# A change to a kernel

A Trainium2 kernel in raw Bass. Each change is traced through the code before it is run; then its result is given, and at the end why.

## The inputs

From the reference program:

~~~python
kernel_name = 'mk_conv_seq_d4_conv_nhwc256_r2_772e75'
~~~

The reference program's inputs, by name, type and shape:

~~~text
x: float32 [2, 32, 32, 128]
L0_conv_qkv_w: float32 [128, 384]
L0_conv_qkv_b: float32 [384]
L0_conv_rpb: float32 [8, 13, 13]
L0_conv_proj_w: float32 [128, 128]
L0_conv_proj_b: float32 [128]
L0_conv_g1_w: float32 [128, 32]
L0_conv_g1_b: float32 [32]
L0_conv_g2_w: float32 [32, 1]
L0_conv_g2_b: float32 [1]
L0_conv_ln_g: float32 [128]
L0_conv_ln_b: float32 [128]
L1_conv_kernel: float32 [3, 3, 128]
L2_conv_Wq: float32 [128, 128]
L2_conv_bq: float32 [128]
L2_conv_Wk: float32 [128, 128]
L2_conv_bk: float32 [128]
L2_conv_Wv: float32 [128, 128]
L2_conv_bv: float32 [128]
L2_conv_gamma: float32 [1]
L3_conv_afno_w1: float32 [2, 16, 8, 64]
L3_conv_afno_b1: float32 [2, 16, 64]
L3_conv_afno_w2: float32 [2, 16, 64, 8]
L3_conv_afno_b2: float32 [2, 16, 8]
L3_conv_wq: float32 [128, 128]
L3_conv_bq: float32 [128]
L3_conv_wk: float32 [128, 128]
L3_conv_bk: float32 [128]
L3_conv_wv: float32 [128, 128]
L3_conv_bv: float32 [128]
L3_conv_lnk_g: float32 [8, 16]
L3_conv_lnk_b: float32 [8, 16]
L3_conv_lnv_g: float32 [8, 16]
L3_conv_lnv_b: float32 [8, 16]
L3_conv_wo: float32 [128, 128]
L3_conv_bo: float32 [128]
L3_conv_w_up: float32 [1024, 128]
L3_conv_b_up: float32 [1024]
L3_conv_w_down: float32 [128, 1024]
L3_conv_b_down: float32 [128]
L3_conv_n1_g: float32 [128]
L3_conv_n1_b: float32 [128]
L3_conv_n2_g: float32 [128]
L3_conv_n2_b: float32 [128]
L3_conv_n3_g: float32 [128]
L3_conv_n3_b: float32 [128]
~~~

## The kernel

This version passes the check below. Parts that the changes do not touch are left out, as marked.

~~~python
from contextlib import ExitStack
import numpy as np
import concourse.bass as bass
from concourse import mybir
F32 = mybir.dt.float32
BF16 = mybir.dt.bfloat16
F32R = mybir.dt.float32r
ALU = mybir.AluOpType
ACT = mybir.ActivationFunctionType
AXIS = mybir.AxisListType
C = 128
IMG, H, W = 2, 32, 32
TOK = H * W
T = IMG * TOK
TILE = 512
NT = T // TILE
NH, HD = 8, 16
HG = 4
NG = NH // HG
NB = IMG * NG
K = 7
NCH = TOK // 128
NEG = -float(2 ** 100)
RMOD = 16
R_SPLIT = 6 * HD
# ... lines 26 to 29 left out
Q_PARTS = (0, 0, 0, 1, 1, 2)
K_PARTS = (0, 1, 2, 0, 1, 0)
PART_RUNS = ((0, 3), (3, 5), (5, 6))
QROWS = 4
KWIN = 10
CROWS, CCOLS = 8, 16
QWIN_R, QWIN_C = 14, 20
NB_AF, BS, EXPF = 16, 8, 8
PE_TAPS = (1, 3, 4, 5, 7)
DVE_TAPS = (0, 2, 6, 8)
HALF = C // 2
KX = W // 2 + 1
NF = KX * IMG * H
DH_G = 16
FF = 8 * C // 128
def window(n):
    return np.clip(np.arange(n) - K // 2, 0, n - K)
def key_rows(qb):
    s = window(H)
    return int(s[QROWS * qb]), int(s[QROWS * qb + QROWS - 1]) + K
def query_rows(rb):
    s = window(H)
    hit = [i for i in range(H) if s[i] < CROWS * (rb + 1) and s[i] + K > CROWS * rb]
    return hit[0], hit[-1] + 1
def query_cols(half):
    return (0, QWIN_C) if half == 0 else (W - QWIN_C, W)
def key_order():
    return np.arange(TOK).reshape(H, W // CCOLS, CCOLS).transpose(1, 0, 2).reshape(-1)
def kx_order():
    return [0, W // 2] + list(range(1, W // 2))
def shape_constants():
# ... lines 61 to 87 left out
    for f in range(W):
        kx = (0, W // 2)[f] if f < 2 else f // 2
        im = f >= 2 and f % 2
        ang = 2 * np.pi * kx * k / W
        f1[:, f] = n * (-np.sin(ang) if im else np.cos(ang))
# ... lines 93 to 120 left out
def place_constants():
    at, parts, n = {}, [], 0
    for name, a in shape_constants().items():
        at[name] = (n, a.shape[1])
        parts.append(a.astype(np.float32))
        n += a.shape[1]
    return at, np.ascontiguousarray(np.concatenate(parts, axis=1))
CAT, CONSTS = place_constants()
def mask_rows():
    row = np.arange(TOK) // W
    s = window(H)
    k = (row[key_order()][None] % RMOD == np.arange(RMOD)[:, None]).astype(np.float32)
    q = np.full((RMOD, TOK), NEG, np.float32)
    for t in range(TOK):
        for r in range(s[row[t]], s[row[t]] + K):
            q[r % RMOD, t] = 0.0
    one = np.ones((2, TOK), np.float32)
    m = np.concatenate([k, one, q], axis=0)
    return np.repeat(m[:, None], HG, axis=1).astype(mybir.dt.np(BF16))
VEC = ["bq0", "bk0", "pb0", "lng0", "lnb0", "g1b", "g2b"] + [f"kc{i}" for i in range(9)] + \
      ["bq2", "bk2", "bv2", "gamma", "n1g", "n1b", "n2g", "n2b", "n3g", "n3b", "bq3", "bk3", "bv3", "bo3", "bdn",
       "lvg", "lvb"] + [f"bup{i}" for i in range(FF)] + [f"ab1_{i}" for i in range(16)] + ["ab2_0", "ab2_1", "bv0"]
VAT = {n: i for i, n in enumerate(VEC)}
# ... lines 144 to 147 left out
def places(ws):
    at, n = {}, 0
    for name, w in ws:
        at[name] = (n, w)
        n += w
    return at, n
def build(nc, io):
# ... lines 155 to 158 left out
    with ctx:
        start = {}
        def sb(name, shape, dt=F32):
            start[name] = (nc.sbuf_base + 31) // 32 * 32
            return ctx.enter_context(nc.sbuf_tensor(name, shape, dt))
        def rounded(name, region, column, shape):
            return nc.alloc_sbuf_tensor_at(name, shape, F32R, offset=start[region] + 4 * column)
        sems = {}
        def sem(name):
            if name not in sems:
                sems[name] = ctx.enter_context(nc.semaphore(name))
            return sems[name]
        ps = ctx.enter_context(nc.psum_tensor("ps", [128, 8, TILE], F32))
# ... lines 172 to 195 left out
        def cc(name):
            o, n = CAT[name]
            return cst[:, o:o + n]
        def vv(name, n=1):
            return vec[:, VAT[name]:VAT[name] + n]
        def ww(t, at, name):
            o, n = at[name]
            return t[:, o:o + n]
        ident, cen, avg, dens = cc("ident"), cc("cen"), cc("avg"), cc("den")
        TAB1 = NH * KWIN * W
        TW = 2 * QWIN_R * QWIN_C
        HT = NH // 2 * TW
        tab1 = r_tab[:, 0:TAB1].rearrange("p (n f v c) -> p n f (v c)", n=NH, f=2, c=CCOLS)
        tab2f = [rounded("tab2hi", "r_tab", TAB1, [C, NH * TW])[:, :], rounded("tab2lo", "r_prt", 0, [C, NH * TW])[:, :]]
        tab2 = [a.rearrange("p (n f u c) -> p n f (u c)", n=NH, f=2, c=QWIN_C) for a in tab2f]
        u_raw = r_p[:, 0:NH * TW]
        stk = r_stk[:, :].bitcast(BF16).rearrange("p (s a h n) -> p s a h n", s=3, a=2, h=HG)
        parts = [r[:, 0:3072].bitcast(BF16).rearrange("p (b a r n) -> p b a r n", b=2, a=2, r=3) for r in (r_prt, r_o)]
# ... lines 214 to 219 left out
        def piece(region, column):
            return region[:, column:column + TILE]
        def rec(i):
            return piece(r_stk, (8192 if i < 4 else -2048) + TILE * i)
# ... lines 224 to 227 left out
        def sqs(k, t):
            return piece(r_p, (2560, 3072, 0, 512)[t] if k == 0 else TILE * t)
        def rss(k, t):
            return piece(r_p, (3584, 4096, 1024, 1536)[t] if k == 0 else 2048 + TILE * t)
        def t1s(k, t):
            return piece(r_p, (4608, 5120, 2048, 5632)[t] if k == 0 else 4096 + TILE * t)
        def cen_bank(k, t):
            return 0 if k == 0 and t < 2 else 4 + t
        def var_bank(k, t):
            return 1 if k == 0 and t < 2 else t
        def den_bank(layer, i):
            return i % 2 if layer == 3 and i < 4 else i
        tmp = r_prt[:, 0:2048].rearrange("p (t n) -> p t n", n=TILE)
        x3n = r_o[:, 0:2048]
# ... lines 242 to 251 left out
        FT = 384
# ... lines 253 to 269 left out
        HRING, GRING, LAG = 8, 4, 4
# ... lines 271 to 276 left out
        scr = nc.dram_tensor("scr", (2, 2, 3, IMG, C, TOK), BF16, kind="Internal").ap()
        block = ctx.enter_context(nc.Block())
        def tile(t):
            return slice(t * TILE, (t + 1) * TILE)
        def mm(out, lhsT, rhs, start=True, stop=True, **kw):
            return nc.tensor.matmul(out, lhsT, rhs, start=start, stop=stop, **kw)
        seg = {}
        for rb in range(H // CROWS):
            a, b = query_rows(rb)
            seg[rb] = [(s, max(a, 16 * s), min(b, 16 * s + 16)) for s in range(2) if max(a, 16 * s) < min(b, 16 * s + 16)]
        U0 = TOK // 128 * HG + 1
        U2 = TILE // 128 * HG + 1
        LEAD0, LEAD2 = 6, 6
        NB2 = 2 * NB
        MAX_DELAY = 5
        def l2_bank(u):
            tail = u - NCH * HG * (NB2 - 1)
            return 4 + u % 3 if tail < 0 else tail % 7
        @block.sync
        def _(sp):
# ... lines 297 to 310 left out
            def load_stack(layer, b):
                img, g, s = b // NG, b % NG, b % 3
                for lo, hi in PART_RUNS:
                    n = hi - lo
                    for a in range(2):
                        rows = slice(HD * g * HG, HD * (g + 1) * HG)
                        src = scr[layer // 2, a, :, img, rows, :].rearrange("r (j h) n -> r j (h n)", h=HG)
                        first = (Q_PARTS, K_PARTS)[a][lo]
                        src = src[first:first + n] if a else src[first:first + 1].to_broadcast([n, HD, HG * TOK])
                        sp.dma_start(stk[HD * lo:HD * hi, s, a].rearrange("p h n -> p (h n)"), src).then_inc(sem(f"stk{layer}_{b}"), 16)
            def store_parts(layer, t):
                for a in range(2):
                    sp.wait_ge(sem("split"), 2 * NT * (layer // 2) + 2 * t + a + 1)
                    sp.dma_start(scr[layer // 2, a, :, t // 2].rearrange("r p n -> p r n")[:, :, tile(t % 2)],
                                 parts[t // 2][:, t % 2, a]).then_inc(sem(f"parts_out{layer}_{t}"), 16)
            def image_stored(layer, img):
                sp.wait_ge(sem(f"parts_out{layer}_{2 * img}"), 32)
                sp.wait_ge(sem(f"parts_out{layer}_{2 * img + 1}"), 32)
# ... lines 329 to 335 left out
            store_parts(0, 3)
            sp.dma_start(u_raw, io["tab2"]).then_inc(sem("in_u"), 16)
            load_stack(0, 1)
            image_stored(0, 1)
            load_stack(0, 2)
            sp.dma_start(w2[:, :], io["w2"]).then_inc(sem("in_w2"), 16)
            for b in range(NB):
                sp.wait_ge(sem("p1_taken0"), U0 * (b + 1))
                for part in range(2):
                    sp.dma_start(stk[K1_L0 + part:K1_L0 + part + 1, b % 3, 0].rearrange("p h (a n) -> p (h a) n", n=128),
# ... lines 346 to 376 left out
        def _(pe):
            def project(layer, src, keys, w, at, suffix, tiles):
                for t in tiles:
                    if layer == 0:
                        pe.wait_ge(sem(f"in_x{t}"), 16)
                        pe.wait_ge(sem("wq_scaled"), 2)
                    for a, name in enumerate(("wq", "wk")):
                        if t >= 2:
                            pe.wait_ge(sem("rem"), 2 * NT * (layer // 2) + 2 * (t - 2) + a + 1)
                        if a and layer == 0 and t % 2 == 0:
                            pe.wait_ge(sem(f"in_xK{t // 2}"), 16)
                        mm(ps[:, 4 + 2 * (t % 2) + a, :], ww(w, at, name + suffix), (src, keys)[a][:, tile(t)]).then_inc(sem("qk"), 1)
            def values(keys, w, at, suffix, bank):
                for j in range(4):
                    if bank:
                        pe.wait_ge(sem("rem"), 2 * NT + NT + j + 1)
                    for i in range(4):
                        c = 4 * j + i
                        last = mm(ps[:, bank + j, 128 * i:128 * i + 128], keys[:, 128 * c:128 * c + 128], ww(w, at, "wv" + suffix))
                    last.then_inc(sem("v"), 1)
            def denominator(layer, i):
                t, g = i // 2, i % 2
                if layer == 3 and 2 <= i < 4:
                    pe.wait_ge(sem("lnd"), i - 1)
                mm(ps[:, den_bank(layer, i), :], dens, oraw[:, 2 * (t // 2) + g, tile(t % 2)]).then_inc(sem("den"), 1)
            def heads(layer, t, wa, wb):
                pe.wait_ge(sem("og"), 2 * NT * (layer - 3) + 2 * t + 2)
                mm(ps[:, t, :], wa, og[:, 2 * t, :], stop=False)
                mm(ps[:, t, :], wb, og[:, 2 * t + 1, :], start=False).then_inc(sem("hb"), 1)
            def centre(k, t, src, ready):
                pe.wait_ge(sem(ready), t + 1)
                mm(ps[:, cen_bank(k, t), :], cen, src(t)).then_inc(sem("cen"), 1)
            def variance(k, t):
                pe.wait_ge(sem("sq"), NT * k + t + 1)
                mm(ps[:, var_bank(k, t), :], avg, sqs(k, t)).then_inc(sem("var"), 1)
            def norm(k, src, ready):
                for t in range(NT):
                    centre(k, t, src, ready)
                    if t:
                        variance(k, t - 1)
                variance(k, NT - 1)
# ... lines 418 to 424 left out
            def l0_first(i):
                b, r = i // U0, i % U0
                bank = i % 2
                if i > 1:
                    pe.wait_ge(sem("p1_taken0"), i - 1)
                if r == 0:
                    pe.wait_ge(sem(f"stk0_{b}"), 6 * 16)
                    pe.wait_ge(sem("in_mask"), 32)
                if r < U0 - 1:
                    qb, h = r // HG, r % HG
                    k0, k1 = key_rows(qb)
# ... lines 436 to 441 left out
            def l0_second(u, between):
# ... lines 443 to 448 left out
                if u % 16 == 0:
                    pe.wait_ge(sem("mrow0"), 32 * (b + 1))
                    pe.wait_ge(sem("tab2_ready"), b % NG + 1)
                if u > 1:
                    pe.wait_ge(sem("exp0"), u - 1)
# ... lines 454 to 487 left out
            def first_up_to(limit):
                nonlocal issued
                while issued < min(limit, NB * U0):
                    l0_first(issued)
                    issued += 1
            pwg = ww(w0, W0A, "pwg0"), ww(w0, W0A, "pwg1")
            def first_image(s):
                if s == 0:
                    pe.wait_ge(sem("p1_taken0"), NB * U0)
                    pe.wait_ge(sem("accev0"), NG)
                if s < 2:
# ... lines 499 to 514 left out
            for s in range(NB * NCH):
                base = U0 + LEAD0 + s * U0 // NCH
                if s == 0:
                    for t in range(NT):
                        pe.wait_ge(sem("g1r"), t + 1)
                        mm(ps[:, 4 + t, :], ww(w0, W0A, "g2w")[0:C // 4, :], g1s[:, t, :]).then_inc(sem("g2"), 1)
                    first_up_to(U0)
                    pe.wait_ge(sem("sig"), NT)
                    pe.wait_ge(sem("identr"), 1)
# ... lines 524 to 536 left out
            def convolve(t):
                img, r0 = t // 2, 16 * (t % 2)
                pe.wait_ge(sem("lnout"), 2 * (img + 1))
                for i in PE_TAPS:
                    dy, dx = i // 3, i % 3
                    last = mm(ps[:, t, :], kd[:, i, :], pad[:, img, r0 + dy:r0 + dy + 16, dx:dx + W],
                              start=i == PE_TAPS[0], stop=i == PE_TAPS[-1])
                last.then_inc(sem("conv"), 1)
            def project2(t):
                pe.wait_ge(sem("x2_ready"), t + 1)
                project(2, x2, x2, w2, W2A, "2", (t,))
# ... lines 548 to 568 left out
            def l2_first(i):
# ... lines 570 to 572 left out
                if i > 1:
                    pe.wait_ge(sem("p1_taken2"), i - 1)
                if n % 2 == 0 and r == 0:
                    pe.wait_ge(sem(f"stk2_{b}"), 6 * 16)
                if r < U2 - 1:
# ... lines 578 to 601 left out
            def l2_values(cc_):
                n, c = cc_ // NCH, cc_ % NCH
                b = n // 2
                if c == 0:
                    if n:
                        pe.wait_ge(sem("accev2"), n)
                pe.wait_ge(sem("exp2"), 4 * cc_ + 4)
                for h in range(HG):
                    last = mm(ps[32 * h:32 * h + 32, 7, :], vaug[:, b // NG * NCH + c, HG * (b % NG) + h, :],
                              pa2[:, (4 * cc_ + h) % 12, :], start=c == 0, stop=c == NCH - 1)
                last.then_inc(sem("pv2"), 1)
            issued = last_unit = 0
            for s in range(NB2 * NCH):
# ... lines 615 to 620 left out
                for h in range(HG):
                    while h != 1 and issued < upto and (issued % U2 < U2 - 1 or 4 * s + h >= last_unit + MAX_DELAY):
                        l2_first(issued)
                        issued += 1
# ... lines 625 to 655 left out
            for m in range(4):
# ... lines 657 to 661 left out
                for ro in range(2):
                    o = slice(64 * ro, 64 * ro + 64)
                    for j in range(8):
                        wgt = zt[:, (8 * img + j) * C + 64 * half:(8 * img + j) * C + 64 * half + 64]
# ... lines 666 to 674 left out
            def af_up(q):
                half, (o, n) = q // 3, ftiles[q % 3]
                for m in range(8):
                    cnt = 8 * q + m
                    if cnt >= 6:
                        pe.wait_ge(sem("ahA" if cnt % 2 == 0 else "ahD"), (cnt - 6) // 2 + 1)
                    mm(ps[:, cnt % 6, 0:n], aw1[:, half, m // 4, m % 4, :], sf[half][:, o:o + n])\
                        .then_inc(sem("au"), 1)
            def af_down(q):
                half, (o, n) = q // 3, ftiles[q % 3]
                pe.wait_ge(sem("ahA"), 4 * (q + 1))
                pe.wait_ge(sem("ahD"), 4 * (q + 1))
                if q > 1:
                    pe.wait_ge(sem("tsh"), q - 1)
                for t in range(2):
                    for p in range(4):
                        last = mm(ps[32 * p:32 * p + 32, 6 + q % 2, 0:n], aw2[:, half, t, p, :],
                                  hid[:, q % 2, 4 * t + p, 0:n], start=t == 0, stop=t == 1)
                last.then_inc(sem("ad"), 1)
# ... lines 694 to 707 left out
            for kp in range(9):
# ... lines 709 to 713 left out
                bank = 5 + kp % 3
                rows = slice(64, 128) if kp == 8 else slice(0, 128)
                for half in range(2):
                    for part in range(2):
# ... lines 718 to 725 left out
                pe.wait_ge(sem("ba_ev"), 10)
                for i in range(4):
                    last = nc.tensor.transpose(ps[:, q, 128 * i:128 * i + 128], zf[:, q * TILE + 128 * i:q * TILE + 128 * i + 128], ident)
                last.then_inc(sem("bc"), 1)
            for t in range(NT):
                pe.wait_ge(sem("bc_ev"), t + 1)
                for i in range(4):
                    last = mm(ps[:, 4 + t, 128 * i:128 * i + 128], zt2[:, t * TILE + 128 * i:t * TILE + 128 * i + 128], cc("g"))
                last.then_inc(sem("bd"), 1)
            norm(2, lambda t: x4[:, tile(t)], "x4_ready")
            pe.wait_ge(sem("lnout"), 2 * NT + NT)
            for a, name in enumerate(("wk3", "wv3")):
                mm(ps[:, 0, 128 * a:128 * a + 128], ww(r_tab, W3A, name), cc("cenhead"))
            pe.wait_ge(sem("cbs"), 2)
            mm(ps[:, 1, 0:256], ones[:, :], cbs).then_inc(sem("gw"), 1)
            for j in range(8):
                if j == 0:
                    pe.wait_ge(sem("gw_ev"), 2)
                for i in range(2):
                    tk = 2 * j + i
                    last = mm(ps[:, j, 256 * i:256 * i + 256], h5[:, 128 * tk:128 * tk + 128], cw)
                last.then_inc(sem("gk"), 1)
            pe.wait_ge(sem("kc_ones"), 1)
            pe.wait_ge(sem("kc"), 8)
            for img in range(IMG):
                for i in range(8):
                    pe.wait_ge(sem("kn"), 4 * img + i // 2 + 1)
                    tk = 8 * img + i
                    mm(ps[:, 3 * img, 0:C + 1], kc[:, tk, 1, 0:C], kc[:, tk, 0, :], start=i == 0, stop=i == 7)
                pe.wait_ge(sem("ksum"), img + 1)
                mm(ps[:, 3 * img + 2, 0:128], ones[:, :], ksum[:, img, :]).then_inc(sem("kv"), 1)
            for img in range(IMG):
                pe.wait_ge(sem("kvt"), img + 1)
                mm(ps[:, 6, 128 * img:128 * img + 128], kvt[:, img, :], ww(r_tab, W3A, "wo3")).then_inc(sem("kw"), 1)
                pe.wait_ge(sem("kw_ev"), img + 1)
                mm(ps[:, 7, 128 * img:128 * img + 128], ww(r_tab, W3A, "wq3"), kws[:, img, :])
                mm(ps[:, 7, 256 + img:257 + img], kws[:, img, :], vv("bq3")).then_inc(sem("km"), 1)
                pe.wait_ge(sem("km_ev"), 2 * img + 2)
            for t in range(NT):
                if t == 0:
                    pe.wait_ge(sem("kvt"), IMG)
                mm(ps[:, t, :], ms[:, t // 2, :], h5[:, tile(t)]).then_inc(sem("att"), 1)
            norm(3, lambda t: xt[:, tile(t)], "x6_ready")
            def three(out, w, x, start, stop):
                mm(out, w[0], x[0], start=start, stop=False)
                mm(out, w[0], x[1], start=False, stop=False)
                return mm(out, w[1], x[0], start=False, stop=stop)
            def up(cnt):
                t, m = cnt // FF, cnt % FF
                if cnt > 5:
                    pe.wait_ge(sem("gelu"), cnt - 5)
                s_ = slice(128 * m, 128 * m + 128)
                three(ps[:, cnt % 6, :], (whi[:, s_], wlo[:, s_]), (x7hi[:, tile(t)], x7lo[:, tile(t)]), True, True)\
                    .then_inc(sem("up"), 1)
            def down(cnt):
                t, m = cnt // FF, cnt % FF
                pe.wait_ge(sem("hidlo"), cnt + 1)
                if t > 1 and m == 0:
                    pe.wait_ge(sem("y_ready"), t - 1)
                s_ = slice(1024 + 128 * m, 1024 + 128 * m + 128)
                three(ps[:, 6 + t % 2, :], (whi[:, s_], wlo[:, s_]), (hidhi[:, cnt % HRING, :], hidlo[:, cnt % HRING, :]), m == 0, m == FF - 1)\
                    .then_inc(sem("down"), 1)
            pe.wait_ge(sem("wsplit"), 2)
            for cnt in range(FF * NT + LAG):
                if cnt < FF * NT:
                    if cnt % FF == 0:
                        pe.wait_ge(sem("x7lo"), cnt // FF + 1)
                    up(cnt)
                if cnt >= LAG:
                    down(cnt - LAG)
        @block.scalar
        def _(act):
            def split(layer, bq, bk, tiles):
                first, end = 2 * tiles[0], 2 * tiles[-1] + 2
                for i in range(first, end + 1):
                    if i < end:
                        t, a = i // 2, i % 2
                        act.wait_ge(sem("qk"), 2 * NT * (layer // 2) + i + 1)
                        nc.scalar.activation(parts[t // 2][:, t % 2, a, 0, :], ps[:, 4 + 2 * (t % 2) + a, :], ACT.Identity,
                                             bias=vv((bq, bk)[a])).then_inc(sem("hi"), 1)
                    if i > first:
                        t, a = (i - 1) // 2, (i - 1) % 2
                        act.wait_ge(sem("rem"), 2 * NT * (layer // 2) + i)
                        nc.scalar.activation(parts[t // 2][:, t % 2, a, 1, :], rem[:, (i - 1) % 2, :], ACT.Copy).then_inc(sem("mid"), 1)
            def normalise(layer, items):
                for i in range(items[0], items[-1] + 2):
                    if i <= items[-1]:
                        act.wait_ge(sem("den"), 2 * NT * (layer - 3) + i + 1)
                        nc.scalar.activation(rec(i), ps[:, den_bank(layer, i), :], ACT.Ln).then_inc(sem("lnd"), 1)
                    if i > items[0]:
                        act.wait_ge(sem("lnd"), 2 * NT * (layer - 3) + i)
                        nc.scalar.activation(rec(i - 1), rec(i - 1), ACT.Exp, scale=-1.0).then_inc(sem("rec"), 1)
            def square(k, t):
                act.wait_ge(sem("cen"), NT * k + t + 1)
                nc.scalar.activation(sqs(k, t), ps[:, cen_bank(k, t), :], ACT.Square).then_inc(sem("sq"), 1)
            def deviation(k, t):
                act.wait_ge(sem("var"), NT * k + t + 1)
                nc.scalar.activation(rss(k, t), ps[:, var_bank(k, t), :], ACT.Ln, bias=eps).then_inc(sem("lv"), 1)
                act.wait_ge(sem("lv"), NT * k + t + 1)
                nc.scalar.activation(rss(k, t), rss(k, t), ACT.Exp, scale=-0.5).then_inc(sem("rs"), 1)
            def norm(k, tiles=range(NT)):
                for t in range(tiles[0], tiles[-1] + 2):
                    if t <= tiles[-1]:
                        square(k, t)
                    if t > tiles[0]:
                        deviation(k, t - 1)
            logexp = "natural_log_exp_and_others"
            nc.scalar.preload_act_table_set(logexp)
            act.wait_ge(sem("in_vec"), 16)
            act.wait_ge(sem("wq_scaled"), 2)
            split(0, "bq0", "bk0", range(NT))
            act.wait_ge(sem("vaug0"), 2)
            for j in range(4):
                act.wait_ge(sem("v"), j + 1)
                nc.scalar.activation(vaug[:, 4 * j:4 * j + 4, :, 0:HD],
                                     ps[:, j, :].rearrange("p (c h d) -> p c h d", c=4, h=NH), ACT.Copy).then_inc(sem("vev0"), 1)
            for t in range(NT):
                act.wait_ge(sem("g1"), t + 1)
                nc.scalar.activation(g1s[:, t, :], ps[0:C // 4, 4 + t, :], ACT.Relu, bias=vv("g1b")[0:C // 4, :]).then_inc(sem("g1r"), 1)
            for t in range(NT):
                act.wait_ge(sem("g2"), t + 1)
                nc.scalar.activation(gate[:, t, :], ps[:, 4 + t, :], ACT.Sigmoid, bias=vv("g2b")).then_inc(sem("sig"), 1)
            nc.scalar.preload_act_table_set(logexp)
            act.wait_ge(sem("in_cst"), 16)
            nc.scalar.activation(identb[:, :], ident, ACT.Copy).then_inc(sem("identb"), 1)
            nc.scalar.activation(identr[:, :], ident, ACT.Copy).then_inc(sem("identr"), 1)
            act.wait_ge(sem("pbe_mm"), 1)
            nc.scalar.activation(pbe, ps[:, 3, 0:1], ACT.Identity, bias=vv("pb0")).then_inc(sem("pbe_ready"), 1)
            act.wait_ge(sem("in_u"), 16)
            for i in range(2):
                s = slice(HT * i, HT * (i + 1))
                nc.scalar.activation(tab2f[0][:, s], u_raw[:, s], ACT.Copy).then_inc(sem("tab_hi"), 1)
            def take0(b):
                act.wait_ge(sem("pv0"), NCH * (b + 1))
                nc.scalar.activation(oraw[:, b, :], ps[:, 6:8, :].rearrange("p s n -> p (s n)"), ACT.Copy).then_inc(sem("accev0"), 1)
            act.wait_ge(sem("tab2_ready"), 2)
            for u in range(16 * NB):
                r0, r1 = query_rows(u // 2 % 4)
                n = (r1 - r0) * QWIN_C
                bank = 2 + 2 * (u % 2)
                act.wait_ge(sem("s2_0"), u + 1)
                if u >= 4:
                    act.wait_ge(sem("pv0"), (u - 4) // 2 + 1)
                nc.scalar.activation(pa0[:, u % 4, :, 0:n], ps[:, bank:bank + 2, 0:n], ACT.Exp).then_inc(sem("exp0"), 1)
                if u % 16 == 1 and u > 16:
                    take0(u // 16 - 1)
                if u > 16 * (NB - 1) and u % 2 == 0:
                    j = u // 2 - NCH * (NB - 1) - 1
                    if j < 2:
                        normalise(3, (2 * j, 2 * j + 1))
                    elif j >= 4:
                        (square, deviation)[j % 2](0, (j - 4) // 2)
            take0(NB - 1)
            deviation(0, 1)
            normalise(3, range(4, 8))
            split(2, "bq2", "bk2", (0,))
            norm(0, (2, 3))
            split(2, "bq2", "bk2", (1,))
            split(2, "bq2", "bk2", (2, 3))
            act.wait_ge(sem("vaug2"), 1)
            for j in range(4):
                act.wait_ge(sem("v"), NT + j + 1)
                for i in range(4):
                    c = 4 * (j % 2) + i
                    nc.scalar.activation(vaug[:, 4 * j + i, :, 0:HD], ps[:, 4 + j, 128 * i:128 * i + 128].rearrange("p (h d) -> p h d", h=NH),
                                         ACT.Copy, scale=cc("mult")[:, c:c + 1]).then_inc(sem("vev2"), 1)
            def take2(n):
                act.wait_ge(sem("pv2"), NCH * (n + 1))
                nc.scalar.activation(oraw[:, n // 2, tile(n % 2)], ps[:, 7, :], ACT.Copy).then_inc(sem("accev2"), 1)
            for u in range(32 * NB2):
                act.wait_ge(sem("s2_2"), u + 1)
                if u >= 12:
                    act.wait_ge(sem("pv2"), (u - 12) // 4 + 1)
                nc.scalar.activation(pa2[:, u % 12, :], ps[:, l2_bank(u), :], ACT.Exp).then_inc(sem("exp2"), 1)
                if u % 32 == 3 and u > 32:
                    take2(u // 32 - 1)
            take2(NB2 - 1)
            normalise(4, range(2 * NT))
            for t in range(NT):
                act.wait_ge(sem("hb"), NT + t + 1)
                nc.scalar.activation(tmp[:, t, :], ps[:, t, :], ACT.Identity, bias=gb2, scale=vv("gamma")).then_inc(sem("gx"), 1)
            norm(1)
            for t in range(NT):
                act.wait_ge(sem("fa"), t + 1)
                nc.scalar.activation(x3t[:, tile(t)], ps[:, t, :], ACT.Copy).then_inc(sem("fa_ev"), 1)
            for t in range(NT):
                act.wait_ge(sem("fc"), t + 1)
                nc.scalar.activation(zt[:, tile(t)], ps[:, t, :], ACT.Copy).then_inc(sem("fc_ev"), 1)
            def take_columns(img, half, eng_copy):
                m = 2 * img + half
                s = sf[half].rearrange("p (k i h) -> p k i h", i=IMG, h=H)
                g0 = ps[:, 4, 96 * m:96 * m + 96].rearrange("p (k h) -> p k h", h=H)
                g1 = ps[:, (5, 6, 7, 0)[m], 0:448].rearrange("p (k h) -> p k h", h=H)
                eng_copy(s[:, 0:3, img, :], g0)
                eng_copy(s[:, 3:KX, img, :], g1)
            for img in range(IMG):
                act.wait_ge(sem("fd"), 4)
                take_columns(img, 0, lambda o, i: nc.scalar.activation(o, i, ACT.Copy).then_inc(sem("fdA"), 1))
            def shrink_in(q):
                half, (o, n) = q // 3, ftiles[q % 3]
                act.wait_ge(sem("ad"), q + 1)
                if q > 1:
                    act.wait_ge(sem("yf"), q - 1)
                nc.scalar.activation(tsh[:, q % 2, 0:n], ps[:, 6 + q % 2, 0:n], ACT.Identity, bias=vv(f"ab2_{half}")).then_inc(sem("tsh"), 1)
            for q in range(6):
                half, (o, n) = q // 3, ftiles[q % 3]
                for m in range(0, 8, 2):
                    act.wait_ge(sem("au"), 8 * q + m + 1)
                    if q > 1:
                        act.wait_ge(sem("ad"), q - 1)
                    nc.scalar.activation(hid[:, q % 2, m, 0:n], ps[:, (8 * q + m) % 6, 0:n], ACT.Relu,
                                         bias=vv(f"ab1_{8 * half + m}")).then_inc(sem("ahA"), 1)
                if q:
                    shrink_in(q - 1)
            shrink_in(5)
            for i in range(5):
                act.wait_ge(sem("ba"), i + 1)
                n = 256 if i == 4 else 512
                for o in range(2):
                    nc.scalar.activation(yt[:, o, 256 * i:256 * i + n // 2].rearrange("p (m c) -> p m c", c=16),
                                         ps[:, i, 0:n].rearrange("p (m o c) -> p m o c", o=2, c=16)[:, :, o, :],
                                         ACT.Copy).then_inc(sem("ba_ev"), 1)
            for t in range(NT):
                act.wait_ge(sem("bc"), t + 1)
                nc.scalar.activation(zt2[:, tile(t)], ps[:, t, :], ACT.Copy).then_inc(sem("bc_ev"), 1)
            norm(2)
            act.wait_ge(sem("gw"), 1)
            nc.scalar.activation(cw, ps[:, 0, 0:256], ACT.Copy).then_inc(sem("gw_ev"), 1)
            nc.scalar.activation(cwb, ps[:, 1, 0:256], ACT.Copy).then_inc(sem("gw_ev"), 1)
            for j in range(8):
                act.wait_ge(sem("kc"), j + 1)
                nc.scalar.activation(ksq[:, 512 * j:512 * j + 512].rearrange("p (m n) -> p m n", n=C), kcm[:, 4 * j:4 * j + 4, 0:C], ACT.Square).then_inc(sem("ksq"), 1)
            for i in range(2):
                s = slice(128 * i, 128 * i + 128)
                act.wait_ge(sem("kvar"), 4 * (i + 1))
                nc.scalar.activation(rsk[:, s], rsk[:, s], ACT.Ln, bias=eps, scale=1.0 / DH_G).then_inc(sem("klv"), 1)
                act.wait_ge(sem("klv"), i + 1)
                nc.scalar.activation(rsk[:, s], rsk[:, s], ACT.Exp, scale=-0.5).then_inc(sem("krs"), 1)
            for img in range(IMG):
                act.wait_ge(sem("kw"), img + 1)
                nc.scalar.activation(kws[:, img, :], ps[:, 6, 128 * img:128 * img + 128], ACT.Copy).then_inc(sem("kw_ev"), 1)
                act.wait_ge(sem("km"), img + 1)
                nc.scalar.activation(ms[:, img, :], ps[:, 7, 128 * img:128 * img + 128], ACT.Copy).then_inc(sem("km_ev"), 1)
                nc.scalar.activation(bvecs[:, img:img + 1], ps[:, 7, 256 + img:257 + img], ACT.Identity, bias=vv("bo3")).then_inc(sem("km_ev"), 1)
            norm(3)
            for cnt in range(FF * NT):
                act.wait_ge(sem("up"), cnt + 1)
                if cnt >= GRING:
                    act.wait_ge(sem("hidlo"), cnt - GRING + 1)
                nc.scalar.activation(hidraw[:, cnt % GRING, :], ps[:, cnt % 6, :], ACT.Gelu, bias=vv(f"bup{cnt % FF}")).then_inc(sem("gelu"), 1)
        @block.vector
        def _(dve):
            v = nc.vector
            def split(layer, bq, bk, tiles):
                for i in range(2 * tiles[0], 2 * tiles[-1] + 2):
                    t, a = i // 2, i % 2
                    dve.wait_ge(sem("hi"), 2 * NT * (layer // 2) + i + 1)
                    if i > 1:
                        dve.wait_ge(sem("mid"), 2 * NT * (layer // 2) + i - 1)
                        dve.wait_ge(sem("split"), 2 * NT * (layer // 2) + i - 1)
                    v.scalar_tensor_tensor(rem[:, i % 2, :], ps[:, 4 + 2 * (t % 2) + a, :], vv((bq, bk)[a]),
                                           parts[t // 2][:, t % 2, a, 0, :], ALU.add, ALU.subtract).then_inc(sem("rem"), 1)
            def maxima(layer, base, nu, k, done):
                if layer == 0:
                    hi, lo, m = mcat[:, 0:k], mcat[:, k:2 * k], mx[:, 0:k]
                else:
                    both = mcat[:, 0:2 * k].rearrange("p (h r a) -> p r h a", h=HG, r=2)
                    hi, lo, m = both[:, 0], both[:, 1], mx[:, 0:k].rearrange("p (h a) -> p h a", h=HG)
                dve.wait_ge(sem(f"p1_taken{layer}"), base + nu - 1)
                v.tensor_scalar(hi, m, -1.0, None, ALU.mult).then_inc(sem(f"mhi{layer}"), 1)
                dve.wait_ge(sem(f"mhi{layer}"), done + 1)
                v.scalar_tensor_tensor(lo, m, -1.0, hi, ALU.mult, ALU.subtract)\
                    .then_inc(sem(f"mcat{layer}"), 1)
                dve.wait_ge(sem(f"s1_{layer}"), base + nu)
                if done:
                    dve.wait_ge(sem(f"mrow{layer}"), (32 if layer == 0 else 64) * done)
                bank = (base + nu - 1) % 2 * (1 if layer == 0 else 2)
                v.tensor_copy(mt[0:2 * k, :], ps[0:2 * k, bank, 0:64].bitcast(BF16)).then_inc(sem(f"p1_taken{layer}"), 1)
            def normalised(layer, items):
                for i in items:
                    dve.wait_ge(sem("rec"), 2 * NT * (layer - 3) + i + 1)
                    v.tensor_tensor(og[:, i, :], oraw[:, 2 * (i // 4) + i % 2, tile(i // 2 % 2)], rec(i), ALU.mult)\
                        .then_inc(sem("og"), 1)
            def norm(k, g, b, out, tiles=range(NT)):
                for t in tiles:
                    dve.wait_ge(sem("rs"), NT * k + t + 1)
                    v.scalar_tensor_tensor(t1s(k, t), ps[:, cen_bank(k, t), :], vv(g), rss(k, t), ALU.mult, ALU.mult).then_inc(sem("ng"), 1)
                    dve.wait_ge(sem("ng"), NT * k + t + 1)
                    dst, src = out(t), t1s(k, t)
                    if len(dst.shape) == 3:
                        src = src.rearrange("p (r c) -> p r c", c=W)
                    v.tensor_scalar(dst, src, vv(b), None, ALU.add).then_inc(sem("lnout"), 1)
            dve.wait_ge(sem("in_w0"), 16)
            dve.wait_ge(sem("in_vec"), 16)
            scale = float(HD) ** -0.5
            v.tensor_scalar(ww(w0, W0A, "wq"), ww(w0, W0A, "wq"), scale, None, ALU.mult).then_inc(sem("wq_scaled"), 1)
            v.tensor_scalar(vv("bq0"), vv("bq0"), scale, None, ALU.mult).then_inc(sem("wq_scaled"), 1)
            v.tensor_scalar(gb2, vv("bv2"), vv("gamma"), None, ALU.mult).then_inc(sem("gb2"), 1)
            split(0, "bq0", "bk0", range(NT))
            dve.wait_ge(sem("in_tab1"), 16)
            for b in range(NB):
                for r in range(U0 - 1):
                    i = U0 * b + r
                    qb, h = r // HG, r % HG
                    k0, k1 = key_rows(qb)
                    n = (k1 - k0) * W
                    o = (k0 - QROWS * qb + K // 2) * CCOLS
                    dve.wait_ge(sem("s1_0"), i + 1)
                    if i > 1:
                        dve.wait_ge(sem("p1_taken0"), i - 1)
                    if r == 0:
                        if b:
                            dve.wait_ge(sem("mcat0"), b)
                    v.tensor_tensor_reduce(junk[:, i % 2, 0:n].rearrange("p (f n) -> p f n", f=2),
                                           ps[:, i % 2, 0:n].rearrange("p (f n) -> p f n", f=2),
                                           tab1[:, HG * (b % NG) + h, :, o:o + n // 2],
                                           1.0, -3.0e38, ALU.add, ALU.max, mx[:, 8 * h + qb:8 * h + qb + 1])\
                        .then_inc(sem("p1_taken0"), 1)
                maxima(0, U0 * b, U0, 32, b)
                if b == 0:
                    for t in range(NT):
                        dve.wait_ge(sem(f"parts_out0_{t}"), 32)
                    for i in range(2):
                        s = slice(HT * i, HT * (i + 1))
                        dve.wait_ge(sem("tab_hi"), i + 1)
                        v.tensor_tensor(tab2f[1][:, s], u_raw[:, s], tab2f[0][:, s].bitcast(F32), ALU.subtract).then_inc(sem("tab2_ready"), 1)
            tap_steps = 0
            def convolve(img):
                nonlocal tap_steps
                dve.wait_ge(sem("lnout"), 2 * (img + 1))
                for j, i in enumerate(DVE_TAPS):
                    for t in (2 * img, 2 * img + 1):
                        r0 = 16 * (t % 2) + i // 3
                        src = pad[:, img, r0:r0 + 16, i % 3:i % 3 + W]
                        dst = x2[:, tile(t)].rearrange("p (r c) -> p r c", c=W)
                        if j == 0:
                            v.tensor_scalar(dst, src, vv(f"kc{i}"), None, ALU.mult).then_inc(sem("tap"), 1)
                        else:
                            dve.wait_ge(sem("tap"), tap_steps - 1)
                            v.scalar_tensor_tensor(dst, src, vv(f"kc{i}"), dst, ALU.mult, ALU.add).then_inc(sem("tap"), 1)
                        tap_steps += 1
            def add_taps(t):
                dve.wait_ge(sem("tap"), len(DVE_TAPS) * 2 * (t // 2 + 1))
                dve.wait_ge(sem("conv"), t + 1)
                v.tensor_tensor(x2[:, tile(t)], ps[:, t, :], x2[:, tile(t)], ALU.add).then_inc(sem("x2_ready"), 1)
            def gated(t):
                dve.wait_ge(sem("hb"), t + 1)
                v.scalar_tensor_tensor(x2[:, tile(t)], ps[:, t, :], pbe, gate[:, t, :], ALU.add, ALU.mult).then_inc(sem("yg"), 1)
                dve.wait_ge(sem("yg"), t + 1)
                v.tensor_tensor(ysum[:, t, :], x2[:, tile(t)], xt[:, tile(t)], ALU.add).then_inc(sem("y3"), 1)
            def norm0(tiles):
                norm(0, "lng0", "lnb0", lambda t: pad[:, t // 2, 1 + 16 * (t % 2):17 + 16 * (t % 2), 1:1 + W], tiles)
            dve.wait_ge(sem("sig"), NT)
            dve.wait_ge(sem("pad0"), 1)
            normalised(3, range(4))
            gated(0)
            gated(1)
            norm0((0, 1))
            convolve(0)
            normalised(3, range(4, 8))
            add_taps(0)
            add_taps(1)
            gated(2)
            gated(3)
            split(2, "bq2", "bk2", (0,))
            norm0((2, 3))
            split(2, "bq2", "bk2", (1,))
            convolve(1)
            add_taps(2)
            add_taps(3)
            split(2, "bq2", "bk2", (2, 3))
            for n in range(NB2):
                for r in range(U2 - 1):
                    i = U2 * n + r
                    qt, h = r // HG, r % HG
                    bank = 2 * (i % 2)
                    dve.wait_ge(sem("s1_2"), i + 1)
                    if r == 0:
                        if n:
                            dve.wait_ge(sem("mcat2"), n)
                    v.tensor_reduce(mx[:, 4 * h + qt:4 * h + qt + 1], ps[:, bank:bank + 2, :], AXIS.XY, ALU.max)\
                        .then_inc(sem("p1_taken2"), 1)
                maxima(2, U2 * n, U2, 16, n)
            normalised(4, range(2 * NT))
            for t in range(NT):
                dve.wait_ge(sem("gx"), t + 1)
                v.tensor_tensor(xt[:, tile(t)], tmp[:, t, :], x2[:, tile(t)], ALU.add).then_inc(sem("x3_ready"), 1)
            norm(1, "n1g", "n1b", lambda t: x3n[:, tile(t)])
            for t in range(NT):
                dve.wait_ge(sem("fb"), t + 1)
                dst = a1.rearrange("p (i j h f) -> p i j h f", i=IMG, j=8, h=H)[:, t // 2, :, 16 * (t % 2):16 * (t % 2) + 16, :]
                v.tensor_copy(dst, ps[:, 4 + t, :].rearrange("p (h j f) -> p j h f", j=8, f=4)).then_inc(sem("fb_ev"), 1)
            for img in range(IMG):
                dve.wait_ge(sem("fd"), 4)
                m = 2 * img + 1
                s = sf[1].rearrange("p (k i h) -> p k i h", i=IMG, h=H)
                v.tensor_copy(s[:, 3:KX, img, :], ps[:, (5, 6, 7, 0)[m], 0:448].rearrange("p (k h) -> p k h", h=H)).then_inc(sem("fdD"), 1)
            dve.wait_ge(sem("fdA"), 4)
            for img in range(IMG):
                m = 2 * img + 1
                v.tensor_copy(s[:, 0:3, img, :], ps[:, 4, 96 * m:96 * m + 96].rearrange("p (k h) -> p k h", h=H)).then_inc(sem("fdD"), 1)
            def shrink(q):
                half, (o, n) = q // 3, ftiles[q % 3]
                dve.wait_ge(sem("tsh"), q + 1)
                v.tensor_scalar(csh[:, q % 2, 0:n], tsh[:, q % 2, 0:n], 0.01, -0.01, ALU.min, ALU.max).then_inc(sem("csh"), 1)
                dve.wait_ge(sem("csh"), q + 1)
                v.tensor_tensor(yf[half][:, o:o + n], tsh[:, q % 2, 0:n], csh[:, q % 2, 0:n], ALU.subtract).then_inc(sem("yf"), 1)
            for q in range(6):
                half, (o, n) = q // 3, ftiles[q % 3]
                for m in range(1, 8, 2):
                    dve.wait_ge(sem("au"), 8 * q + m + 1)
                    if q > 1:
                        dve.wait_ge(sem("ad"), q - 1)
                    v.tensor_scalar(hid[:, q % 2, m, 0:n], ps[:, (8 * q + m) % 6, 0:n], vv(f"ab1_{8 * half + m}"), 0.0,
                                    ALU.add, ALU.max).then_inc(sem("ahD"), 1)
                if q:
                    shrink(q - 1)
            shrink(5)
            zv = zf.rearrange("p (i h f) -> p i f h", i=IMG, f=W)
            for kp in range(9):
                dve.wait_ge(sem("bb"), kp + 1)
                n, f0, fn = (128, 0, 2) if kp == 0 else (128, 30, 2) if kp == 8 else (256, 4 * kp - 2, 4)
                v.tensor_copy(zv[:, :, f0:f0 + fn, :], ps[:, 5 + kp % 3, 0:n].rearrange("p (i f h) -> p i f h", i=IMG, h=H))\
                    .then_inc(sem("bb_ev"), 1)
            for t in range(NT):
                dve.wait_ge(sem("bd"), t + 1)
                v.tensor_tensor(x4[:, tile(t)], ps[:, 4 + t, :], x3n[:, tile(t)], ALU.add).then_inc(sem("x4a"), 1)
                dve.wait_ge(sem("x4a"), t + 1)
                v.tensor_tensor(x4[:, tile(t)], x4[:, tile(t)], xt[:, tile(t)], ALU.add).then_inc(sem("x4_ready"), 1)
            norm(2, "n2g", "n2b", lambda t: h5[:, tile(t)])
            for a, b in enumerate(("bk3", "bv3")):
                v.tensor_scalar(cbs[:, 128 * a:128 * a + 128], cc("cenhead"), vv(b), None, ALU.mult).then_inc(sem("cbs"), 1)
            dve.wait_ge(sem("gw_ev"), 2)
            bias2 = cwb.rearrange("p (a n) -> p a n", a=2).unsqueeze(1).to_broadcast([C, 2, 2, C])
            for j in range(8):
                dve.wait_ge(sem("gk"), j + 1)
                v.tensor_tensor(kc[:, 2 * j:2 * j + 2, :, 0:C], ps[:, j, :].rearrange("p (t a n) -> p t a n", t=2, a=2), bias2, ALU.add).then_inc(sem("kc"), 1)
            for j in range(8):
                dve.wait_ge(sem("ksq"), j + 1)
                v.tensor_reduce(rsk[:, 32 * j:32 * j + 32], ksq[:, 512 * j:512 * j + 512].rearrange("p (g d) -> p g d", d=DH_G),
                                AXIS.X, ALU.add).then_inc(sem("kvar"), 1)
            for j in range(8):
                dve.wait_ge(sem("krs"), j // 4 + 1)
                kv_ = kcm[:, 4 * j:4 * j + 4, 0:C].rearrange("p m (g d) -> p m g d", d=DH_G)
                rs_ = rsk[:, 32 * j:32 * j + 32].rearrange("p (m g) -> p m g", m=4).unsqueeze(3).to_broadcast([C, 4, 8, DH_G])
                v.tensor_tensor(kv_, kv_, rs_, ALU.mult).then_inc(sem("kn"), 1)
                if j % 4 == 3:
                    img = j // 4
                    dve.wait_ge(sem("kn"), j + 1)
                    v.tensor_reduce(ksum[:, img, :], kc[:, 8 * img:8 * img + 8, 0, 0:C].rearrange("p t n -> p n t"), AXIS.X, ALU.add)\
                        .then_inc(sem("ksum"), 1)
            done = [0]
            def step(ins):
                done[0] += 1
                ins.then_inc(sem("kvchain"), 1)
                dve.wait_ge(sem("kvchain"), done[0])
            lkg, lkb = ww(r_tab, W3A, "lkg"), ww(r_tab, W3A, "lkb")
            for img in range(IMG):
                dve.wait_ge(sem("kv"), img + 1)
                step(v.tensor_copy(sv, ps[:, 3 * img, C:C + 1]))
                step(v.tensor_tensor(kvx[:, 0, :], ps[:, 3 * img, 0:128], lkg, ALU.mult))
# ... lines 1187 to 1197 left out
            for t in range(NT):
                dve.wait_ge(sem("lnout"), 3 * NT + t + 1)
                v.tensor_copy(x7hi[:, tile(t)], x7[:, tile(t)]).then_inc(sem("x7hi"), 1)
                dve.wait_ge(sem("x7hi"), t + 1)
                v.tensor_tensor(x7lo[:, tile(t)], x7[:, tile(t)], x7hi[:, tile(t)].bitcast(F32), ALU.subtract).then_inc(sem("x7lo"), 1)
            def finish(t):
                dve.wait_ge(sem("down"), FF * (t + 1))
                v.scalar_tensor_tensor(x2[:, tile(t)], ps[:, 6 + t % 2, :], vv("bdn"), x7[:, tile(t)], ALU.add, ALU.add)\
                    .then_inc(sem("y_ready"), 1)
            for cnt in range(FF * NT):
# ... lines 1208 to 1212 left out
                dve.wait_ge(sem("hidhi"), cnt + 1)
                v.tensor_tensor(hidlo[:, s, :], hidraw[:, g, :], hidhi[:, s, :].bitcast(F32), ALU.subtract).then_inc(sem("hidlo"), 1)
                if cnt >= FF and cnt % FF == LAG + 1:
                    finish(cnt // FF - 1)
            finish(NT - 1)
        @block.gpsimd
        def _(pool):
            g = nc.gpsimd
            def split(layer):
                for i in range(2 * NT):
                    t, a = i // 2, i % 2
                    pool.wait_ge(sem("mid"), 2 * NT * (layer // 2) + i + 1)
                    g.tensor_tensor(parts[t // 2][:, t % 2, a, 2, :], rem[:, i % 2, :], parts[t // 2][:, t % 2, a, 1, :], ALU.subtract)\
                        .then_inc(sem("split"), 1)
            g.memset(zerob[:, :], 0.0).then_inc(sem("zeros"), 1)
# ... lines 1228 to 1254 left out
            pool.wait_ge(sem("wsplit"), 1)
            g.tensor_tensor(wlo[:, :], r_tab[:, o:o + 2048], whi[:, :].bitcast(F32), ALU.subtract).then_inc(sem("wsplit"), 1)
            pool.wait_ge(sem("lnout"), 3 * NT)
            g.memset(kc[:, :, 0, C:C + 1], 1.0).then_inc(sem("kc_ones"), 1)
# ... lines 1259 to 1285 left out
def pack(**a):
# ... lines 1287 to 1291 left out
    def column(x):
        out = np.zeros((C, 1), f)
        out[:x.size, 0] = x
        return out
    def every(x):
        return np.broadcast_to(x.reshape(1, -1), (C, x.size)).astype(f)
# ... lines 1298 to 1323 left out
    E = BS * EXPF
# ... lines 1325 to 1341 left out
    def row(names):
        return np.ascontiguousarray(np.concatenate([np.asarray(w[n], f) for n, _ in names], axis=1))
# ... lines 1344 to 1348 left out
def kernel(**inputs):
    import concourse.bacc as bacc
    from concourse.bass_utils import run_bass_kernel_spmd
    arrays = pack(**{k: np.asarray(a) for k, a in inputs.items()})
    nc = bacc.Bacc("TRN2", target_bir_lowering=False, num_devices=1)
    io = {n: nc.dram_tensor(f"in_{n}", a.shape, mybir.dt.from_np(a.dtype), kind="ExternalInput").ap() for n, a in arrays.items()}
    io["out"] = nc.dram_tensor("y", (C, T), F32, kind="ExternalOutput").ap()
    build(nc, io)
    r = run_bass_kernel_spmd(nc, [{f"in_{n}": a for n, a in arrays.items()}], core_ids=[0])
    y = r.results[0]["y"]
    return np.ascontiguousarray(y.T).reshape(IMG, H, W, C)
~~~

## The check

Each version is built for the chip and then run in the instruction-level simulator with its race detector on. The run must end, and the outputs must be finite and agree with the reference within bounds. A version can fail by a data race, a semaphore race, a deadlock, NaN or inf, wrong values, a read of memory that it has not written, or a refusal by the build. The simulator fills memory that was never written with NaN and refuses most reads of bytes that still belong to an earlier tile.

## Change 1, to the kernel above

~~~diff
--- before.py
+++ after.py
@@ -1022,9 +1022,15 @@
             v.tensor_scalar(vv("bq0"), vv("bq0"), scale, None, ALU.mult).then_inc(sem("wq_scaled"), 1)
             v.tensor_scalar(gb2, vv("bv2"), vv("gamma"), None, ALU.mult).then_inc(sem("gb2"), 1)
             split(0, "bq0", "bk0", range(NT))
+            def table_rest(i):
+                s = slice(HT * i, HT * (i + 1))
+                dve.wait_ge(sem("tab_hi"), i + 1)
+                v.tensor_tensor(tab2f[1][:, s], u_raw[:, s], tab2f[0][:, s].bitcast(F32), ALU.subtract).then_inc(sem("tab2_ready"), 1)
             dve.wait_ge(sem("in_tab1"), 16)
             for b in range(NB):
                 for r in range(U0 - 1):
+                    if b == 1 and r == U0 // 2:
+                        table_rest(1)
                     i = U0 * b + r
                     qb, h = r // HG, r % HG
                     k0, k1 = key_rows(qb)
@@ -1045,10 +1051,7 @@
                 if b == 0:
                     for t in range(NT):
                         dve.wait_ge(sem(f"parts_out0_{t}"), 32)
-                    for i in range(2):
-                        s = slice(HT * i, HT * (i + 1))
-                        dve.wait_ge(sem("tab_hi"), i + 1)
-                        v.tensor_tensor(tab2f[1][:, s], u_raw[:, s], tab2f[0][:, s].bitcast(F32), ALU.subtract).then_inc(sem("tab2_ready"), 1)
+                    table_rest(0)
             tap_steps = 0
             def convolve(img):
                 nonlocal tap_steps
~~~

### Trace

1. Diff, in order. Hunk 1 defines `table_rest(i)` on the vector engine (wait `tab_hi >= i+1`; subtract into half `i` of `tab2f[1]`; increment `tab2_ready`) and calls `table_rest(1)` inside the first-pass loop at `b == 1 and r == U0 // 2`. Hunk 2 replaces the loop over both halves after `maxima` of b = 0 by `table_rest(0)` alone. Buffers: `u_raw` (r_p), `tab2hi` (r_tab), `tab2lo` (r_prt). Semaphores: `tab_hi`, `tab2_ready`. No new allocation, PSUM bank or shape.

2. Operands and waits moved. The instruction text is unchanged, on the same engine, with the same three operands. The removed block held one wait, `tab_hi >= i+1`, and it travels into the function. The wait for `parts_out0_{t}` >= 32, which protects `r_prt` from being overwritten while it is still being stored, stays before `table_rest(0)`. The vector engine passes it before it can reach `table_rest(1)`, so the second half is covered too. Name scope: `table_rest` is defined before the loop and uses `HT`, `tab2f`, `u_raw`, all defined above. Closed.

3. Position of the moved increment. TOK = 1024, so U0 = 1024 // 128 * 4 + 1 = 33, and U0 // 2 = 16. The call comes just before unit i = 33 + 16 = 49. The vector queue first passes r = 15 of b = 1, which is i = 48, with `dve.wait_ge(sem("s1_0"), i + 1)`, i.e. s1_0 >= 49. So `tab2_ready` reaches 2 only after PE has finished first-pass unit 48, that is, after PE has issued 49 units. Before the change it reached 2 right after unit 32.

4. Who waits on `tab2_ready`? PE: `pe.wait_ge(sem("tab2_ready"), b % NG + 1)` at u % 16 == 0. For b = 0 (u = 0) it needs 1, which `table_rest(0)` gives. For b = 1 (u = 16) it needs 2. Taken alone, that split by head group fits: the first half holds heads 0 to 3, used by group 0.
   The other waiter is ACT: `act.wait_ge(sem("tab2_ready"), 2)`, placed once before `for u in range(16 * NB)`. The diff leaves it alone, so no `exp0` increment can occur until `tab2_ready` is 2.

5. Question: can PE issue unit 48 before it needs `exp0`? In `l0_second`, `if u > 1: pe.wait_ge(sem("exp0"), u - 1)`. u = 0 and u = 1 have no `exp0` wait; u = 2 needs exp0 >= 1. There are NB * NCH = 32 steps s, and ACT's 16 * NB = 64 units make two second-pass units per step, so u = 2 belongs to s = 1.

6. First-pass lead by hand, from `base = U0 + LEAD0 + s * U0 // NCH`: s = 0 gives 33 + 6 + 0 = 39; s = 1 gives 39 + 33 // 8 = 43; s = 2 gives 39 + 66 // 8 = 47; s = 3 gives 39 + 99 // 8 = 51. Unit 48 needs a limit of at least 49, first met by the printed base at s = 3, whose second-pass units are u = 6 and 7. The lines that pass limits to `first_up_to` within a step, and the body of `between`, are left out. Even a full step ahead, at s = 1, the printed base yields 47, two short of 49.

7. Following the chain. PE at u = 2 waits for exp0 >= 1. ACT waits for tab2_ready >= 2 before its first Exp. The vector engine has taken the units issued so far (about 39 to 47) and waits on s1_0 for the next, at or below 49. PE alone increments s1_0 and is stopped at u = 2. The engine queues are in order here, so no later PE unit can overtake the wait. No other printed increment of `exp0` or `tab2_ready` exists. The cycle PE → ACT → DVE → PE closes.

8. Remaining places. Could the delayed subtract race with a later writer of `u_raw`? The layer norm squares write r_p pieces only from the late batch (u > 16 * (NB - 1)) on, far behind the ACT wait for 2. The first-half readers use bytes disjoint from half 1 of `tab2lo`. No race is found there.

9. Weighing. The only fault found is the circular wait in step 7, and it does not depend on timing, given the printed lead of 6 units plus about 4 per step. What remains uncertain is the left-out limits to `first_up_to`, which would have to run at least six units past the base of s = 1 to escape. The forecast is a hang early in layer 0's second pass, with ACT still waiting for the second half of the table.

Verdict before the run: it deadlocks (chance of passing: 5 in 100).

### Result

The version deadlocked.

~~~text
DeadlockException: Deadlock detected!
simulate(): machine quiescent with 54 timeline(s) still parked — deadlock:
  core 0 I-116: parked on SemWait { wait: SyncWait { sync_type: semaphore, id: 121, ant_name: Some("p1_taken0"), wait_mode: sem_ge_imm, wait_value: Some(66), wait_reg: None }, receive_overhead_ns: 0 }
  core 0 I-3531: parked on SemWait { wait: SyncWait { sync_type: semaphore, id: 158, ant_name: Some("tab2_ready"), wait_mode: sem_ge_imm, wait_value: Some(2), wait_reg: None }, receive_overhead_ns: 4 }
  core 0 I-398: parked on SemWait { wait: SyncWait { sync_type: semaphore, id: 160, ant_name: Some("exp0"), wait_mode: sem_ge_imm, wait_value: Some(1), wait_reg: None }, receive_overhead_ns: 29 }
~~~

## Why change 1 failed

Another version passed the same check. Against the failing version:

~~~diff
--- before.py
+++ after.py
@@ -858,7 +858,7 @@
             def take0(b):
                 act.wait_ge(sem("pv0"), NCH * (b + 1))
                 nc.scalar.activation(oraw[:, b, :], ps[:, 6:8, :].rearrange("p s n -> p (s n)"), ACT.Copy).then_inc(sem("accev0"), 1)
-            act.wait_ge(sem("tab2_ready"), 2)
+            act.wait_ge(sem("tab2_ready"), 1)
             for u in range(16 * NB):
                 r0, r1 = query_rows(u // 2 % 4)
                 n = (r1 - r0) * QWIN_C
~~~

The message shows two links of a closed cycle of waits; the code gives the third. The change calls `table_rest(1)` at `b == 1 and r == U0 // 2`. With U0 = 33 that is just before unit i = 49, so the vector engine must first pass the wait `s1_0` >= 49 of unit 48. Only then can `tab2_ready` reach 2.

ACT still has `act.wait_ge(sem("tab2_ready"), 2)` ahead of its whole Exp loop, so I-3531 parks and `exp0` stays at 0. PE reaches u = 2 and parks at `pe.wait_ge(sem("exp0"), u - 1)`: this is I-398, value 1. The vector engine likely waits for a first-pass unit that PE has not issued; the printed lines do not name it. I-116, on `p1_taken0` >= 66 = 2 * 33, is a downstream victim: the sync queue waits for the end of b = 1.

In the earlier passing kernel both halves were made right after unit 32, which PE's `first_up_to(U0)` issues at s = 0, so neither half depended on an Exp.

The repair lowers ACT's wait to 1. It is a cure: PE itself waits `tab2_ready` >= `b % NG + 1` before using each half, and ACT's Exp follows `s2_0`. The rule, a semaphore wait whose increment depends on the waiter, comes from the code. A chip would hang too: the Trainium skill's page on debugging hangs lists unsatisfiable semaphore waits as a cause. Not run there.

The trace in hindsight. Steps 4 to 7 decided it: ACT's unchanged wait for 2, PE's `exp0` wait at u = 2, and unit 48 being out of reach. The message shows the first two directly. Recounted: U0 = 33, call before i = 49, bases 39, 43, 47 and 51, and exp0 >= 1 at u = 2 all agree. Step 7's claim that PE alone increments `s1_0` rested on left-out lines, as no increment of it is printed. Step 6 rested on left-out lines, the limits given to `first_up_to` and the body of `between`; the deadlock settles that PE did not issue far enough. Step 5's placing of u = 2 in s = 1 rested on unit counts, not a printed call.

To carry over. When half of a producer's work is moved later, recheck every waiter on its semaphore, including one on another engine that still asks for the full count, and follow whether the moved half needs that waiter's progress.
